# A change to a kernel

A Trainium2 kernel in raw Bass. Each change is traced through the code before it is run; then its result is given, and at the end why.

## The inputs

From the reference program:

~~~python
kernel_name = 'mk_seq_postln_d1_jaxref_r4_642d9f'
_drawn_inputs = setup_inputs
def setup_inputs(seed: int=0):
    np.random.seed(seed)
    _w = jnp.asarray
    def _L0_attn_setup():
        import jax, jax.numpy as jnp
        import numpy as np
        B, T, C, H = (4, 1024, 512, 16)
        Dh = C // H
        def _feature_map(x):
            return jax.nn.elu(x) + 1.0
        key = jax.random.key(seed)
        ks = jax.random.split(key, 7)
        s = 0.02
        return {'x': jax.random.normal(ks[0], (B, T, C), dtype=jnp.float32), 'cos': jax.random.uniform(ks[1], (T, Dh), dtype=jnp.float32), 'sin': jax.random.uniform(ks[2], (T, Dh), dtype=jnp.float32), 'Wq': jax.random.normal(ks[3], (C, C), dtype=jnp.float32) * s, 'Wk': jax.random.normal(ks[4], (C, C), dtype=jnp.float32) * s, 'Wv': jax.random.normal(ks[5], (C, C), dtype=jnp.float32) * s, 'Wo': jax.random.normal(ks[6], (C, C), dtype=jnp.float32) * s}
    _L0_attn_in = _L0_attn_setup()
    def _L0_ffn_setup():
        import jax, jax.numpy as jnp
        import numpy as np
        B, S, D, E, TOPK = (4, 512, 512, 8, 2)
        key = jax.random.key(seed)
        k1, k2, k3 = jax.random.split(key, 3)
        x = jax.random.normal(k1, (B, S, D), dtype=jnp.float32)
        gate_w = jax.random.normal(k2, (E, D), dtype=jnp.float32) * 0.02
        expert_w = jax.random.normal(k3, (E, D, D), dtype=jnp.float32) / np.sqrt(D)
        expert_b = jnp.zeros((E, D), dtype=jnp.float32)
        return {'x': x, 'gate_w': gate_w, 'expert_w': expert_w, 'expert_b': expert_b}
    _L0_ffn_in = _L0_ffn_setup()
    _d = {'L0_attn_x': _L0_attn_in['x'], 'L0_attn_cos': _L0_attn_in['cos'], 'L0_attn_sin': _L0_attn_in['sin'], 'L0_attn_Wq': _L0_attn_in['Wq'], 'L0_attn_Wk': _L0_attn_in['Wk'], 'L0_attn_Wv': _L0_attn_in['Wv'], 'L0_attn_Wo': _L0_attn_in['Wo'], 'L0_ffn_gate_w': _L0_ffn_in['gate_w'], 'L0_ffn_expert_w': _L0_ffn_in['expert_w'], 'L0_ffn_expert_b': _L0_ffn_in['expert_b']}
    _x0 = _d['L0_attn_x']
    _d['L0_attn_x'] = jax.random.normal(jax.random.fold_in(jax.random.key(seed), 1), (4, 512, 512), dtype=_x0.dtype)
    del _x0
    return _d
def setup_inputs(seed=0):
    import zlib
    import numpy as np
    out = dict(_drawn_inputs(seed))
    spreads = {'L0_ffn_expert_b': (0.0, 0.1)}
    factors = {'L0_attn_Wq': 6.525, 'L0_attn_Wk': 3.951}
    for name, (base, spread) in spreads.items():
        noise = np.random.default_rng([zlib.crc32(name.encode()), seed]).standard_normal(out[name].shape)
        drawn = base * np.exp(spread * noise) if base else spread * noise
        out[name] = jnp.asarray(drawn.astype(out[name].dtype))
    for name, factor in factors.items():
        out[name] = (out[name] * factor).astype(out[name].dtype)
    return out
~~~

## The kernel

This version passes the check below. Parts that the changes do not touch are left out, as marked.

~~~python
from contextlib import ExitStack
import concourse.bass as bass
from concourse import mybir
F32 = mybir.dt.float32
F32R = mybir.dt.float32r
I32 = mybir.dt.int32
ALU = mybir.AluOpType
ACT = mybir.ActivationFunctionType
AX_X = mybir.AxisListType.X
ds = bass.ds
P = 128
N_EXPERTS, N_TOKENS, TOP = 8, 2048, 2
# ... lines 13 to 18 stand in the diff
for _n, _w in _widths:
    COL[_n] = slice(C_END, C_END + _w)
    C_END += _w
NB, TPB = 4, 4
NT = NB * TPB
# ... lines 24 to 27 left out
CHUNKS = [_mixed] * (NB - 1) + [_last]
# ... lines 29 to 41 stand in the diff
            [("wo", c, 1), ("out", c, 2), ("xt", c, 0), ("en", d, 0)],
            [("nx", c, 1), ("tr", c, 2), ("lg", c, 0), ("en", d, 1)],
            [("wo", c, 2), ("out", c, 3), ("xt", c, 1), ("en", d, 2)],
# ... lines 45 to 51 stand in the diff
            kvs = {("K", 0): (c, 3), ("K", 1): (b, 0), ("K", 2): (b, 1), ("K", 3): (b, 2), ("Q", 0): (b, 3)}
# ... lines 53 to 57 left out
            if b == 2 and chunk[0] == "Q":
                e, k = chunk[1] // 2, chunk[1] % 2 * 2
                todo += [(n, e, k + i) for i in range(2) for n in ("eh", "el")]
# ... lines 61 to 76 stand in the diff
    HG = P // DH
    E = N_EXPERTS
    GW = P + 2
# ... lines 80 to 90 stand in the diff
        def sem(name):
            return ctx.enter_context(nc.semaphore(name))
        acc = sb("acc", [P, NT, C])
        rowT_hi = sb("rowT_hi", [P, 2, KC, P], F32R)
        rowT_lo = sb("rowT_lo", [P, 2, KC, P], F32R)
# ... lines 96 to 121 stand in the diff
        first = sb("first", [P, E])
        skip = sb("skip", [P, E])
        with ExitStack() as early:
# ... lines 125 to 138 left out
            kvbd = sb("kvbd", [P, KC, OW], F32, early)
# ... lines 140 to 153 stand in the diff
        bias_lo = sb("bias_lo", [P, C])
# ... lines 155 to 168 stand in the diff
        rank = cst[:, COL["RANK"]].rearrange("p (t e) -> p t e", e=E)
        ebase = cst[:, COL["EBASE"]].rearrange("p (t e) -> p t e", e=E)
        ps = ctx.enter_context(nc.psum_tensor("ps", [P, 8, C], F32))
        B_WO, B_KV, B_OUT, B_X1 = 2, 3, 5, 7
# ... lines 173 to 178 stand in the diff
            return 0 if m >= NT - TPB and m % 2 else B_OUT
# ... lines 180 to 182 left out
        cst_in, gate_in, x_in, bias_in = sem("cst_in"), sem("gate_in"), sem("x_in"), sem("bias_in")
# ... lines 184 to 197 stand in the diff
        ew_ready = sem("ew_ready")
        gate_hi_ready, gate_ready = sem("gate_hi_ready"), sem("gate_ready")
        proj_done, exp_done, kq_taken, kq_ready = sem("proj_done"), sem("exp_done"), sem("kq_taken"), sem("kq_ready")
        v_ready, kv_done, kvbd_ready = sem("v_ready"), sem("kv_done"), sem("kvbd_ready")
        out_done, den_ready, z_ready, attn_ready = sem("out_done"), sem("den_ready"), sem("z_ready"), sem("attn_ready")
        tr_done, attnT_hi_ready, attnT_ready = sem("tr_done"), sem("attnT_hi_ready"), sem("attnT_ready")
        wo_done, h_ready = sem("wo_done"), sem("h_ready")
        stats_ready, mv_ready, var_ready = sem("stats_ready"), sem("mv_ready"), sem("var_ready")
        rstd_ready, norm_ready, x1_ready = sem("rstd_ready"), sem("norm_ready"), sem("x1_ready")
# ... lines 207 to 218 stand in the diff
        def projected(b, kind, i):
            return NCH * b + CHUNKS[b].index((kind, i)) + 1
        def at_least(eng, semaphore, value):
            if value > 0:
                eng.wait_ge(semaphore, value)
# ... lines 224 to 230 left out
        def _(sp):
# ... lines 232 to 244 left out
                load_xT(0, i)
# ... lines 246 to 253 stand in the diff
                if name == "x":
                    load_xT(b, i)
                if name == "nx":
                    m = TPB * b + i
                    sp.wait_ge(x1_ready, m + 1)
# ... lines 259 to 269 left out
            sp.wait_ge(scattered, 16 * TOP * NT)
            def load_slots(s, q):
                if not isinstance(s, int) or s >= 2:
                    sp.wait_ge(slot_in_done[q], (s - q) * 8)
                row = sp.value_load(plan[0:1, 1, s:s + 1] if isinstance(s, int) else plan[0:1, 1, ds(s, 1)],
# ... lines 275 to 322 stand in the diff
                if name == "en":
                    enter(TPB * b + i)
# ... lines 325 to 359 stand in the diff
                tok = slice(i * P, (i + 1) * P)
# ... lines 361 to 372 left out
            def exp_of(b, kind, i):
# ... lines 374 to 376 left out
                nc.scalar.activation(exp_sb[:, n % 2, :], ps[:, at % 2, :], ACT.Exp).then_inc(exp_done, 1)
            def take_v(b, i):
                at = CHUNKS[b].index(("V", i))
                act.wait_ge(proj_done, projected(b, "V", i))
                act.wait_ge(zeroed, 2)
# ... lines 382 to 387 stand in the diff
                nc.scalar.copy(attnT_hi[:, :, :], ps[:, out_bank(m), :].rearrange("p (k t) -> p k t", k=KC))\
# ... lines 389 to 397 left out
            for name, b, i in TODO:
# ... lines 399 to 408 left out
                    expert_high(b, i)
# ... lines 410 to 418 stand in the diff
                    nc.scalar.copy(rowT_hi[:, m % 2, :, :], ps[:, B_X1, :].rearrange("p (k t) -> p k t", k=KC))\
                        .then_inc(x1T_hi_ready, 1)
                elif name == "gt" and i == 1:
                    act.wait_ge(diff_ready, b + 1)
                    nc.scalar.activation(g2[:, :], diff[:, :], ACT.Exp).then_inc(expd_ready, 1)
# ... lines 424 to 429 left out
            nc.scalar.copy(gT[:, :, :], ps[:, 5, :].rearrange("p (q t) -> p q t", q=NT // 4)).then_inc(gT_ready, 1)
            def row_high(s, q):
                act.wait_ge(rowtr_done, s + 1)
                if not isinstance(s, int) or s >= 2:
# ... lines 434 to 452 stand in the diff
            def link(ins):
                steps[0] += 1
                ins.then_inc(step, 1)
                dve.wait_ge(step, steps[0])
# ... lines 457 to 488 left out
            def take_out(m):
# ... lines 490 to 497 left out
                for c in range(2):
                    half = slice(c * 2 * P, (c + 1) * 2 * P)
                    nc.vector.tensor_tensor(
# ... lines 501 to 503 left out
                        .to_broadcast([P, 2, HG, DH]), ALU.mult).then_inc(attn_ready, 1)
            def attnT_low(m):
                dve.wait_ge(attnT_hi_ready, m + 1)
# ... lines 507 to 577 stand in the diff
            split_w(0, w_hl[:, 0], w_raw[0])
# ... lines 579 to 585 left out
            for name, b, i in TODO:
# ... lines 587 to 609 left out
                elif name == "lg":
                    dve.wait_ge(logits_done, m + 1)
                    nc.vector.tensor_reduce(logit[:, i, :], ps[:, B_X1, 0:2 * E].rearrange("p (a e) -> p e a", a=2),
                                            AX_X, ALU.add).then_inc(logits_read, 1)
                elif name == "gt":
# ... lines 615 to 621 stand in the diff
            link(nc.vector.tensor_tensor(before[:, :, :], tiles[:, :].unsqueeze(1).to_broadcast([P, E, E]),
# ... lines 623 to 642 left out
            for q in (2, 3):
                nc.vector.tensor_tensor(gate4[:, :, q * E:(q + 1) * E], gates[:, :, :],
                                        gate4[:, :, 0:E].bitcast(F32), ALU.subtract).then_inc(gate4_ready, 1)
# ... lines 646 to 648 left out
            def row_low(s, q):
# ... lines 650 to 663 stand in the diff
            link(nc.vector.tensor_scalar(bias_rows[:, :], bias_lo[:, :], is_lo, None, ALU.mult))
# ... lines 665 to 667 left out
            dve.wait_ge(x1_stored, 16 * NT)
            for t in range(NT):
                dve.wait_ge(bias_done, t + 1)
# ... lines 671 to 705 stand in the diff
                for k in range(KC):
# ... lines 707 to 710 left out
                    last = nc.tensor.matmul(bank, lhs_lo(k), rhs_hi(k), start=False, stop=(k == KC - 1))
# ... lines 712 to 769 left out
                      3 * KC if m == 0 else None).then_inc(wo_done, 1)
# ... lines 771 to 777 stand in the diff
            def logits(m):
                pe.wait_ge(x1T_ready, m + 1)
                to = ps[:, B_X1, 0:2 * E]
                for k in range(KC):
                    nc.tensor.matmul(to, rowT_hi[:, m % 2, k, :], gate_hl[:, k, :], start=(k == 0), stop=False)
# ... lines 783 to 794 stand in the diff
# ... lines 795 to 816 left out
            for q in range(NT // 4):
                last = nc.tensor.transpose(ps[:, 5, q * P:(q + 1) * P],
                                           gate4[:, 4 * q:4 * q + 4, :].rearrange("p t r -> p (t r)").bitcast(F32),
# ... lines 820 to 830 stand in the diff
                                  min_val=0, max_val=E - 1)
                pe.wait_ge(ew_ready, e * KC + KC)
                pe.wait_ge(rowT_ready, s + 1)
                if not isinstance(s, int) or s >= 2:
                    pe.wait_ge(y_used, s - 1)
                three(ps[:, q, :], lambda k: rowT_hi[:, q, k, :], lambda k: rowT_lo[:, q, k, :],
                      lambda k: ew[:, ds(e, 1), HIP, k, :], lambda k: ew[:, ds(e, 1), LOP, k, :]).then_inc(y_done, 1)
            pe.wait_ge(bias_ready, 1)
            pe.wait_ge(gT_ready, 1)
            for t in range(NT):
                at_least(pe, bias_used, t - 3)
                here = slice(t % 4 * 32, t % 4 * 32 + 32)
# ... lines 843 to 864 stand in the diff
# ... lines 865 to 867 left out
    B, T, C = x.shape
    rows = np.ascontiguousarray(x.reshape(B * T, C))
# ... lines 870 to 872 left out
    E = N_EXPERTS
    part, f32 = np.arange(P), np.float32
    consts = np.zeros((P, C_END), f32)
# ... lines 876 to 878 left out
    consts[:, COL["RANK"]] = np.tile(np.arange(E, 0, -1), 4)
    consts[:, COL["EBASE"]] = np.tile(np.arange(E) * REGION, 4)
# ... lines 881 to 883 left out
# ... lines 884 to 889 stand in the diff
        "wkT": by_block(L0_attn_Wk), "wvT": by_block(L0_attn_Wv),
        "wqT": by_block(L0_attn_Wq), "woT": by_block(L0_attn_Wo),
# ... lines 892 to 901 stand in the diff
    r = run_bass_kernel_spmd(nc, [arrays], core_ids=[0])
    return r.results[0]["out"].reshape(B, T, C)
~~~

## The check

Each version is built for the chip and then run in the instruction-level simulator with its race detector on. The run must end, and the outputs must be finite and agree with the reference within bounds. A version can fail by a data race, a semaphore race, a deadlock, NaN or inf, wrong values, a read of memory that it has not written, or a refusal by the build. The simulator fills memory that was never written with NaN and refuses most reads of bytes that still belong to an earlier tile.

## Change 1, to the kernel above

~~~diff
--- before.py
+++ after.py
@@ -13,6 +13,7 @@
 NS = TOP * N_TOKENS // P + N_EXPERTS - 1
 REGION = N_TOKENS
 TABLE = N_EXPERTS * REGION + N_EXPERTS * P
+ENTRY = 3
 _widths = [("IDENT", P), ("TRI", P), ("ONES", P), ("RANK", 4 * N_EXPERTS), ("EBASE", 4 * N_EXPERTS),
            ("BEFORE", N_EXPERTS ** 2), ("SLOT", NS), ("SLOTROW", NS), ("HI", 1), ("LO", 1), ("HALF", 2)]
 COL, C_END = {}, 0
@@ -29,13 +30,14 @@
 NCH = len(_mixed)
 KQ = [[c for c in chunks if c[0] != "V"] for chunks in CHUNKS]
 NKQ = len(KQ[0])
+GROUPS = [(0, 4), (4, 8), (8, 12), (12, 15), (15, 16)]
 def schedule():
     todo = []
     for b in range(NB):
         c, n, d = b - 1, b + 1, b - 2
         after = [
-            [("out", c, 0), ("gt", d, 0)],
-            [("gt", d, 1)],
+            [("lg", d, 3), ("gt", d, 0)],
+            [("out", c, 0), ("gt", d, 1)],
             [("tr", c, 0), ("gt", d, 2)],
             [("wo", c, 0), ("out", c, 1), ("rt", d, 0)],
             [("nx", c, 0), ("tr", c, 1)],
@@ -45,7 +47,7 @@
             [("nx", c, 2), ("tr", c, 3), ("lg", c, 1), ("en", d, 3)],
             [("wo", c, 3), ("xt", c, 2), ("x", n, 0)],
             [("nx", c, 3), ("lg", c, 2), ("x", n, 1), ("x", n, 2)],
-            [("xt", c, 3), ("x", n, 3), ("lg", c, 3)],
+            [("xt", c, 3), ("x", n, 3)],
         ]
         for chunk, steps in zip(CHUNKS[b], after):
             todo.append((chunk[0], b, chunk[1]))
@@ -61,16 +63,21 @@
     c, d = NB - 1, NB - 2
     def we(e, k):
         return [("eh", e, k), ("el", e, k)]
-    todo += [("out", c, 0), ("out", c, 1), ("gt", d, 0), ("tr", c, 0), ("tr", c, 1), ("wo", c, 0), ("gt", d, 1),
-             ("nx", c, 0), ("wo", c, 1), ("out", c, 2), ("gt", d, 2), ("rt", d, 0), ("tr", c, 2), ("xt", c, 0),
-             ("nx", c, 1), ("en", d, 0)] + we(2, 0) + we(2, 1) + [
-             ("wo", c, 2), ("out", c, 3), ("tr", c, 3), ("lg", c, 0), ("xt", c, 1), ("nx", c, 2), ("en", d, 1)] + \
-        we(2, 2) + we(2, 3) + [
-             ("wo", c, 3), ("lg", c, 1)] + we(3, 0) + we(3, 1) + [("xt", c, 2), ("nx", c, 3), ("lg", c, 2)] + \
-        we(3, 2) + we(3, 3) + [("xt", c, 3), ("en", d, 2), ("en", d, 3), ("lg", c, 3)] + [
-             ("gt", c, 0), ("gt", c, 1), ("gt", c, 2), ("rt", c, 0)] + [("en", c, t) for t in range(TPB)]
+    todo.remove(("wo", d, 3))
+    todo.remove(("nx", d, 3))
+    todo.remove(("xt", d, 3))
+    todo += [("out", c, 0), ("out", c, 1), ("wo", d, 3), ("tr", c, 0), ("tr", c, 1), ("nx", d, 3), ("wo", c, 0),
+             ("xt", d, 3), ("nx", c, 0), ("out", c, 2), ("lg", d, 3), ("wo", c, 1), ("gt", d, 0), ("tr", c, 2),
+             ("xt", c, 0), ("nx", c, 1)] + we(2, 0) + we(2, 1) + [
+             ("out", c, 3), ("gt", d, 1), ("wo", c, 2), ("tr", c, 3), ("lg", c, 0), ("xt", c, 1), ("nx", c, 2),
+             ("gt", d, 2)] + we(2, 2) + we(2, 3) + [
+             ("wo", c, 3), ("lg", c, 1), ("rt", d, 0), ("xt", c, 2)] + we(3, 0) + [
+             ("en", d, 0), ("lg", c, 2), ("gt", c, 0), ("nx", c, 3), ("gt", c, 1), ("xt", c, 3)] + we(3, 1) + [
+             ("gt", c, 2), ("en", d, 1), ("lg", c, 3), ("en", d, 2), ("en", d, 3), ("rt", c, 0)] + [
+             ("en", c, t) for t in range(3)] + [("gt", c + 1, t) for t in range(3)] + [("rt", c + 1, 0), ("en", c, 3)]
+    todo += we(3, 2) + we(3, 3)
     return todo
-def build(nc, x, xT, wkT, wvT, wqT, woT, gateT, expert_w, expert_b, consts, token_ids, out):
+def build(nc, x, xT, wkT, wvT, wqT, woT, gateT, expert_w, expert_b, consts, no_entries, entries, out):
     C = x.shape[-1]
     KC = C // P
     NH, DH = 16, 32
@@ -80,11 +87,12 @@
     OW = P + HG
     EPS = 1e-5
     HIP, LOP = 0, 1
+    RING = 4
     TODO = schedule()
     assert x.shape[0] == N_TOKENS == NT * P and expert_w.shape[0] == E and KC == 4
     x1_rows = nc.dram_tensor("x1_rows", (N_TOKENS, C), F32, kind="Internal").ap()
-    y_rows = nc.dram_tensor("y_rows", (NS * P, C), F32, kind="Internal").ap()
-    table = nc.dram_tensor("table", (TABLE, 2), I32, kind="Internal").ap()
+    y_rows = nc.dram_tensor("y_rows", (TOP * N_TOKENS + TABLE, C), F32, kind="Internal").ap()
+    table = nc.dram_tensor("table", (TABLE, ENTRY), I32, kind="Internal").ap()
     with ExitStack() as ctx:
         def sb(name, shape, dt=F32, stack=ctx):
             return stack.enter_context(nc.sbuf_tensor(name, shape, dt))
@@ -96,26 +104,26 @@
         gate_raw = sb("gate_raw", [P, KC, E])
         gate_hl = sb("gate_hl", [P, KC, 2 * E], F32R)
         cst = sb("cst", [P, C_END])
-        ids = sb("ids", [P, NT], I32)
         stats = sb("stats", [P, 6])
-        mv = sb("mv", [P, 2])
-        var_eps = sb("var_eps", [P, 1])
-        rstd = sb("rstd", [P, 1])
-        nbias = sb("nbias", [P, 1])
+        mv = sb("mv", [P, 2, 2])
+        var_eps = sb("var_eps", [P, 2])
+        rstd = sb("rstd", [P, 2])
+        nbias = sb("nbias", [P, 2])
         logit = sb("logit", [P, TPB, E])
         work = sb("work", [P, NT, E])
+        at1 = sb("at1", [P, TPB, E])
+        at2 = sb("at2", [P, TPB, E])
         one1 = sb("one1", [P, NT, E])
         one2 = sb("one2", [P, NT, E])
         chosen = sb("chosen", [P, NT, E])
         earlier = sb("earlier", [P, NT + 1, E])
-        place = sb("place", [P, NT, E])
         top1 = sb("top1", [P, TPB])
         top2 = sb("top2", [P, TPB])
-        pick = sb("pick", [P, NT])
+        pick = sb("pick", [P, TOP, TPB])
         diff = sb("diff", [P, TPB])
         g1 = sb("g1", [P, TPB])
         g2 = sb("g2", [P, TPB])
-        entry = sb("entry", [P, NT, TOP, 2], I32)
+        entry = sb("entry", [P, NT, TOP, ENTRY], I32)
         entry_at = sb("entry_at", [P, TOP, NT], I32)
         tiles_i = sb("tiles_i", [P, E], I32)
         tiles = sb("tiles", [P, E])
@@ -140,14 +148,15 @@
             attn = sb("attn", [P, 2, C], F32, early)
             attnT_hi = sb("attnT_hi", [P, KC, P], F32R, early)
             attnT_lo = sb("attnT_lo", [P, KC, P], F32R, early)
-            zeros = sb("zeros", [P, TABLE * 2 // P], I32, early)
             den = sb("den", [P, NH], F32, early)
             zden = sb("zden", [P, NH], F32, early)
         with ExitStack() as raws:
+            y_in = sb("y_in", [P, NT, TOP, C], F32, raws)
+        with ExitStack() as raws:
             ew = sb("ew", [P, E, 2, KC, C], F32R, raws)
         ew_raw = [sb(f"ew_raw{e}", [P, 2, KC, C]) for e in range(E)]
-        rows = sb("rows", [P, 2, C])
-        y_sb = sb("y_sb", [P, 2, C])
+        rows = sb("rows", [P, RING, C])
+        y_sb = sb("y_sb", [P, RING, C])
         bias_rows = sb("bias_rows", [P, C], F32R)
         bias_raw = sb("bias_raw", [P, C])
         bias_hi = sb("bias_hi", [P, C], F32R)
@@ -155,14 +164,12 @@
         gT = sb("gT", [P, NT // 4, P], F32R)
         gates = sb("gates", [P, NT, E])
         gate4 = sb("gate4", [P, NT, 4 * E], F32R)
-        y_at = sb("y_at", [P, TOP, NT], I32)
-        first_p = sb("first_p", [P, E])
         before = sb("before", [P, E, E])
         is_past = sb("is_past", [1, NS, E - 1])
         past_w = sb("past_w", [1, NS, E - 1])
         plan_f = sb("plan_f", [1, 2, NS])
         plan = sb("plan", [1, 2, NS], I32)
-        slot_in = sb("slot_in", [P, NS, 2], I32)
+        slot_in = sb("slot_in", [P, NS, ENTRY], I32)
         ident, minus_half = cst[:, COL["IDENT"]], cst[:, COL["HALF"]][:, 0:1]
         is_hi, is_lo = cst[:, COL["HI"]], cst[:, COL["LO"]]
         ones, tri = cst[:, COL["ONES"]], cst[:, COL["TRI"]]
@@ -173,6 +180,8 @@
         kv_ps = ps[:, B_KV:B_KV + 2, 0:2 * GW].rearrange("p b (g n) -> p b g n", g=2)
         kvbd_v = kvbd[:, :, :].rearrange("p (b g) n -> p b g n", g=2)
         PLACE, COUNT = slice(64, 64 + TPB * E), slice(128, 128 + E)
+        def place_bank(g):
+            return B_KV if GROUPS[g][0] >= NT - 2 * TPB else B_X1
         def bias_bank(t):
             return 2 + t % 4
         def out_bank(m):
@@ -184,14 +193,13 @@
         w_in = [sem(f"w{n}_in") for n in "kvqo"]
         xT_in = [sem(f"xT{i}_in") for i in range(TPB)]
         ew_in = [sem(f"ew{e}_in") for e in range(E)]
-        x1_stored, table_zeroed, scattered = sem("x1_stored"), sem("table_zeroed"), sem("scattered")
+        x1_stored, table_emptied, scattered = sem("x1_stored"), sem("table_emptied"), sem("scattered")
         slot_in_done = [sem("slot_in0"), sem("slot_in1")]
-        rows_in = [sem("rows_in0"), sem("rows_in1")]
-        y_stored = [sem("y_stored0"), sem("y_stored1")]
-        added = [[sem(f"added{c}_{q}") for q in range(4)] for c in range(TOP)]
-        stored = [sem("stored0"), sem("stored1")]
+        rows_in = [sem(f"rows_in{q}") for q in range(RING)]
+        y_stored = [sem(f"y_stored{q}") for q in range(RING)]
+        y_in_done = [sem(f"y_in{t}") for t in range(NT)]
+        stored = sem("stored")
         zeroed = sem("zeroed")
-        zeros_ready = sem("zeros_ready")
         xT_hi_ready, xT_ready = sem("xT_hi_ready"), sem("xT_ready")
         w_hi_ready, w_ready = sem("w_hi_ready"), sem("w_ready")
         ew_hi_ready = sem("ew_hi_ready")
@@ -207,12 +215,12 @@
         x1tr_done, x1T_hi_ready, x1T_ready = sem("x1tr_done"), sem("x1T_hi_ready"), sem("x1T_ready")
         logits_done, logits_read, step, diff_ready = sem("logits_done"), sem("logits_read"), sem("step"), sem("diff_ready")
         expd_ready, chosen_ready, place_done = sem("expd_ready"), sem("chosen_ready"), sem("place_done")
-        place_read, entry_ready, plan_ready, y_at_ready = sem("place_read"), sem("entry_ready"), sem("plan_ready"), sem("y_at_ready")
+        place_read, entry_ready, plan_ready = sem("place_read"), sem("entry_ready"), sem("plan_ready")
         gate4_ready, gtr_done, gT_ready = sem("gate4_ready"), sem("gtr_done"), sem("gT_ready")
         rowtr_done, rowT_hi_ready, rowT_ready = sem("rowtr_done"), sem("rowT_hi_ready"), sem("rowT_ready")
         y_done, y_used = sem("y_done"), sem("y_used")
         bias_hi_ready, bias_ready, bias_done, bias_used = sem("bias_hi_ready"), sem("bias_ready"), sem("bias_done"), sem("bias_used")
-        y_out = sem("y_out")
+        y_summed, y_added, y_out = sem("y_summed"), sem("y_added"), sem("y_out")
         ew_src = expert_w.rearrange("e (k p) o -> e p k o", p=P)
         def kq_number(b, kind, i):
             return KQ[b].index((kind, i)) + 1
@@ -246,8 +254,7 @@
             load_w(2, wqT, w_raw[2][:, LOP])
             load_w(3, woT, wo_raw[:, LOP])
             sp.dma_start(acc[:, :, :], x.rearrange("(t p) c -> p t c", p=P)).then_inc(x_in, 16)
-            sp.wait_ge(zeros_ready, 1)
-            sp.dma_start(table.rearrange("(p r) n -> p (r n)", p=P), zeros[:, :]).then_inc(table_zeroed, 16)
+            sp.dma_start(table, no_entries).then_inc(table_emptied, 16)
             load_expert(0)
             load_expert(1)
             for name, b, i in TODO:
@@ -275,48 +282,42 @@
                                     min_val=0, max_val=TABLE - P)
                 sp.dma_start(slot_in[:, s, :] if isinstance(s, int) else slot_in[:, ds(s, 1), :],
                              table[ds(row, P), :]).then_inc(slot_in_done[q], 16)
-            def store_y(s, q):
-                sp.wait_ge(y_used, s + 1)
-                sp.dma_start(y_rows[s * P:(s + 1) * P, :] if isinstance(s, int) else y_rows[ds(s * P, P), :],
-                             y_sb[:, q, :]).then_inc(y_stored[q], 16)
-            AHEAD = 6
-            for s in range(AHEAD):
-                load_slots(s, s % 2)
             for s in range(2):
-                store_y(s, s)
-                load_slots(s + AHEAD, s)
-            with sp.Fori(1, (NS - AHEAD - 1) // 2) as j:
+                load_slots(s, s)
+            with sp.Fori(1, NS // 2) as j:
                 for q in range(2):
-                    store_y(2 * j + q, q)
-                    load_slots(2 * j + (q + AHEAD), q)
-            for s in range(NS - AHEAD - 1, NS):
-                store_y(s, s % 2)
-                if s + AHEAD < NS:
-                    load_slots(s + AHEAD, s % 2)
+                    load_slots(2 * j + q, q)
+            load_slots(NS - 1, 0)
+            sp.wait_ge(ew_ready, E * KC)
+            sp.wait_ge(y_used, NS)
+            for q in range(RING):
+                sp.wait_ge(y_stored[q], 16 * ((NS - q + RING - 1) // RING))
+            for t in range(NT):
+                sp.dma_start(y_in[:, t, :, :], y_rows[TOP * t * P:TOP * (t + 1) * P, :]
+                             .rearrange("(p c) n -> p c n", c=TOP)).then_inc(y_in_done[t], 16)
             for t in range(NT):
                 sp.wait_ge(y_out, t + 1)
-                sp.dma_start(out[t * P:(t + 1) * P, :], y_sb[:, t % 2, :]).then_inc(stored[t % 2], 16)
-            for s in stored:
-                sp.wait_ge(s, 16 * (NT // 2))
+                sp.dma_start(out[t * P:(t + 1) * P, :], acc[:, t, :]).then_inc(stored, 16)
+            sp.wait_ge(stored, 16 * NT)
         @block.gpsimd
         def _(pool):
             pool.dma_start(cst[:, :], consts).then_inc(cst_in, 16)
             pool.dma_start(gate_raw[:, :, :], gateT).then_inc(gate_in, 16)
-            pool.dma_start(ids[:, :], token_ids).then_inc(gate_in, 16)
+            pool.dma_start(entry[:, :, :, :], entries).then_inc(gate_in, 16)
             nc.gpsimd.memset(kvbd[:, :, :], 0.0).then_inc(zeroed, 1)
             nc.gpsimd.memset(v_sb[:, :, :, :], 1.0).then_inc(zeroed, 1)
-            nc.gpsimd.memset(zeros[:, :], 0).then_inc(zeros_ready, 1)
             def power(n):
                 pool.wait_ge(var_ready, n + 1)
-                nc.gpsimd.tensor_tensor(rstd[:, :], var_eps[:, :], minus_half, ALU.pow).then_inc(rstd_ready, 1)
+                nc.gpsimd.tensor_tensor(rstd[:, n % 2:n % 2 + 1], var_eps[:, n % 2:n % 2 + 1], minus_half, ALU.pow).then_inc(rstd_ready, 1)
             def enter(t):
-                pool.wait_ge(entry_ready, t // TPB + 1)
+                group = [lo <= t < hi for lo, hi in GROUPS].index(True)
+                pool.wait_ge(entry_ready, group + 1)
                 for c in range(TOP):
                     pool.indirect_dma_start(
                         out=table, out_offset=bass.IndirectOffsetOnAxis(ap=entry_at[:, c, t:t + 1], axis=0),
                         in_=entry[:, t, c, :], in_offset=None).then_inc(scattered, 16)
             pool.wait_ge(cst_in, 16)
-            pool.wait_ge(table_zeroed, 16)
+            pool.wait_ge(table_emptied, 16)
             for name, b, i in TODO:
                 if name == "wo":
                     power(TPB * b + i)
@@ -325,35 +326,31 @@
                 if name == "el":
                     expert_low(pool, nc.gpsimd, b, i)
             pool.wait_ge(x1_stored, 16 * NT)
-            for s in range(NS):
-                if s == 4:
+            LATER = 4
+            for s in range(NS + LATER):
+                if s == LATER:
                     for k in range(KC):
                         expert_low(pool, nc.gpsimd, E - 1, k)
-                pool.wait_ge(slot_in_done[s % 2], 16 * (s // 2 + 1))
-                at_least(pool, rowtr_done, s - 1)
-                pool.indirect_dma_start(
-                    out=rows[:, s % 2, :], out_offset=None, in_=x1_rows,
-                    in_offset=bass.IndirectOffsetOnAxis(ap=slot_in[:, s, 0:1], axis=0)).then_inc(rows_in[s % 2], 16)
-            pool.wait_ge(y_at_ready, 1)
-            pool.wait_ge(bias_used, NT)
-            for s in range(2):
-                pool.wait_ge(y_stored[s], 16 * ((NS + 1 - s) // 2))
-            def add(c, t):
-                if c == 1:
-                    pool.wait_ge(added[0][t % 4], 16 * (t // 4 + 1))
-                pool.indirect_dma_start(
-                    out=acc[:, t, :], out_offset=None, in_=y_rows,
-                    in_offset=bass.IndirectOffsetOnAxis(ap=y_at[:, c, t:t + 1], axis=0),
-                    compute_op=ALU.add).then_inc(added[c][t % 4], 16)
+                if s < NS:
+                    pool.wait_ge(slot_in_done[s % 2], 16 * (s // 2 + 1))
+                    at_least(pool, rowtr_done, s - RING + 1)
+                    pool.indirect_dma_start(
+                        out=rows[:, s % RING, :], out_offset=None, in_=x1_rows,
+                        in_offset=bass.IndirectOffsetOnAxis(ap=slot_in[:, s, 0:1], axis=0))\
+                        .then_inc(rows_in[s % RING], 16)
+                if s >= LATER:
+                    z = s - LATER
+                    pool.wait_ge(y_used, z + 1)
+                    pool.indirect_dma_start(
+                        out=y_rows, out_offset=bass.IndirectOffsetOnAxis(ap=slot_in[:, z, 2:3], axis=0),
+                        in_=y_sb[:, z % RING, :], in_offset=None).then_inc(y_stored[z % RING], 16)
             for t in range(NT + 2):
                 if t < NT:
-                    add(0, t)
+                    pool.wait_ge(y_in_done[t], 16)
+                    nc.gpsimd.tensor_tensor(y_in[:, t, 0, :], y_in[:, t, 0, :], y_in[:, t, 1, :], ALU.add)\
+                        .then_inc(y_summed, 1)
                 if t >= 2:
-                    add(1, t - 2)
-                if t >= 5:
-                    power(NT + t - 5)
-            for t in range(NT - 3, NT):
-                power(NT + t)
+                    power(NT + t - 2)
         @block.scalar
         def _(act):
             def split_x(b, i):
@@ -382,6 +379,10 @@
                 at_least(act, kv_done, TPB * b + i - 1)
                 nc.scalar.copy(v_sb[:, i % 2, :, 0:P],
                                ps[:, at % 2, :].rearrange("p (g n) -> p g n", g=KC)).then_inc(v_ready, 1)
+            def normalise(n, m, ready):
+                act.wait_ge(norm_ready, n + 1)
+                nc.scalar.activation(acc[:, m, :], acc[:, m, :], ACT.Identity, bias=nbias[:, n % 2:n % 2 + 1],
+                                     scale=rstd[:, n % 2:n % 2 + 1]).then_inc(ready, 1)
             def attnT_high(m):
                 act.wait_ge(tr_done, m + 1)
                 at_least(act, wo_done, m)
@@ -410,9 +411,7 @@
                 elif name == "tr":
                     attnT_high(m)
                 elif name == "nx":
-                    act.wait_ge(norm_ready, m + 1)
-                    nc.scalar.activation(acc[:, m, :], acc[:, m, :], ACT.Identity, bias=nbias[:, :],
-                                         scale=rstd[:, :]).then_inc(x1_ready, 1)
+                    normalise(m, m, x1_ready)
                 elif name == "xt":
                     act.wait_ge(x1tr_done, m + 1)
                     at_least(act, logits_done, m - 1)
@@ -434,19 +433,15 @@
                     act.wait_ge(y_done, s - 1)
                 nc.scalar.copy(rowT_hi[:, q, :, :], ps[:, 6 + q, :].rearrange("p (k t) -> p k t", k=KC))\
                     .then_inc(rowT_hi_ready, 1)
-            for s in range(4):
+            for s in range(RING):
                 row_high(s, s % 2)
-            with act.Fori(2, NS // 2) as j:
-                row_high(2 * j, 0)
-                row_high(2 * j + 1, 1)
-            row_high(NS - 1, 0)
+            with act.Fori(1, NS // RING) as j:
+                for q in range(RING):
+                    row_high(RING * j + q, q % 2)
+            for s in range(NS // RING * RING, NS):
+                row_high(s, s % 2)
             for t in range(NT):
-                act.wait_ge(norm_ready, NT + t + 1)
-                if t < 2:
-                    act.wait_ge(y_stored[t], 16 * ((NS + 1 - t) // 2))
-                at_least(act, stored[t % 2], 16 * (t // 2))
-                nc.scalar.activation(y_sb[:, t % 2, :], acc[:, t, :], ACT.Identity, bias=nbias[:, :],
-                                     scale=rstd[:, :]).then_inc(y_out, 1)
+                normalise(NT + t, t, y_out)
         @block.vector
         def _(dve):
             steps = [0]
@@ -507,71 +502,70 @@
                 nc.vector.tensor_tensor(attnT_lo[:, :, :], ps[:, out_bank(m), :].rearrange("p (k t) -> p k t", k=KC),
                                         attnT_hi[:, :, :].bitcast(F32), ALU.subtract).then_inc(attnT_ready, 1)
             def statistics(n, a):
+                q = n % 2
                 nc.vector.bn_stats(stats[:, :], a).then_inc(stats_ready, 1)
                 dve.wait_ge(stats_ready, n + 1)
-                nc.vector.bn_aggr(mv[:, :], stats[:, :]).then_inc(mv_ready, 1)
+                nc.vector.bn_aggr(mv[:, q, :], stats[:, :]).then_inc(mv_ready, 1)
                 dve.wait_ge(mv_ready, n + 1)
-                nc.vector.tensor_scalar(var_eps[:, :], mv[:, 1:2], EPS, None, ALU.add).then_inc(var_ready, 1)
+                nc.vector.tensor_scalar(var_eps[:, q:q + 1], mv[:, q, 1:2], EPS, None, ALU.add).then_inc(var_ready, 1)
             def norm_bias(n):
+                q = n % 2
                 dve.wait_ge(rstd_ready, n + 1)
-                nc.vector.tensor_scalar(nbias[:, :], mv[:, 0:1], rstd[:, 0:1], -1.0, ALU.mult, ALU.mult)\
+                nc.vector.tensor_scalar(nbias[:, q:q + 1], mv[:, q, 0:1], rstd[:, q:q + 1], -1.0, ALU.mult, ALU.mult)\
                     .then_inc(norm_ready, 1)
             def take_wo(m):
                 dve.wait_ge(wo_done, m + 1)
                 a = acc[:, m, :]
                 nc.vector.tensor_tensor(a, ps[:, B_WO, :], a, ALU.add).then_inc(h_ready, 1)
                 dve.wait_ge(h_ready, m + 1)
-                at_least(dve, x1_ready, m)
+                at_least(dve, x1_ready, m - 1)
                 statistics(m, a)
-            def argmax(one, top):
-                w, p = work[:, 0:TPB, :], pick[:, 0:TPB]
-                link(nc.vector.tensor_reduce(top[:, :], w, AX_X, ALU.max))
-                link(nc.vector.tensor_tensor(one, w, top[:, :].unsqueeze(2).to_broadcast([P, TPB, E]), ALU.is_equal))
-                link(nc.vector.tensor_tensor(one, one, rank, ALU.mult))
+            def argmax(w, one, top, p, ranks):
+                like = [P, one.shape[1], E]
+                link(nc.vector.tensor_reduce(top, w, AX_X, ALU.max))
+                link(nc.vector.tensor_tensor(one, w, top.unsqueeze(2).to_broadcast(like), ALU.is_equal))
+                link(nc.vector.tensor_tensor(one, one, ranks, ALU.mult))
                 link(nc.vector.tensor_reduce(p, one, AX_X, ALU.max))
-                link(nc.vector.tensor_tensor(one, one, p.unsqueeze(2).to_broadcast([P, TPB, E]), ALU.is_equal))
-            def choose(b, part):
-                at = slice(TPB * b, TPB * b + TPB)
-                w, o1, o2 = work[:, 0:TPB, :], one1[:, at, :], one2[:, at, :]
+                link(nc.vector.tensor_tensor(one, one, p.unsqueeze(2).to_broadcast(like), ALU.is_equal))
+            def choose(g, part):
+                lo, hi = GROUPS[g]
+                n, at, l = hi - lo, slice(lo, hi), slice(lo % TPB, lo % TPB + hi - lo)
+                w, o1, o2, p, ranks = work[:, 0:n, :], one1[:, at, :], one2[:, at, :], pick[:, 0, 0:n], rank[:, 0:n, :]
+                t1, t2 = top1[:, 0:n], top2[:, 0:n]
                 if part == 0:
-                    dve.wait_ge(logits_read, TPB * b + TPB)
-                    link(nc.vector.tensor_copy(w, logit[:, :, :]))
-                    argmax(o1, top1)
+                    dve.wait_ge(logits_read, hi)
+                    argmax(logit[:, l, :], o1, t1, p, ranks)
                 elif part == 1:
                     link(nc.vector.tensor_scalar(w, o1, -3.0e38, None, ALU.mult))
-                    link(nc.vector.tensor_tensor(w, w, logit[:, :, :], ALU.add))
-                    argmax(o2, top2)
-                    nc.vector.tensor_tensor(diff[:, :], top2[:, :], top1[:, :], ALU.subtract).then_inc(diff_ready, 1)
+                    link(nc.vector.tensor_tensor(w, w, logit[:, l, :], ALU.add))
+                    argmax(w, o2, t2, p, ranks)
+                    nc.vector.tensor_tensor(diff[:, 0:n], t2, t1, ALU.subtract).then_inc(diff_ready, 1)
                 else:
                     nc.vector.tensor_tensor(chosen[:, at, :], o1, o2, ALU.add).then_inc(chosen_ready, 1)
-                    dve.wait_ge(chosen_ready, (TPB + 1) * b + 1)
-                    for t in range(TPB * b, TPB * b + TPB):
+                    dve.wait_ge(chosen_ready, lo + g + 1)
+                    for t in range(lo, hi):
                         nc.vector.tensor_tensor(earlier[:, t + 1, :], earlier[:, t, :], chosen[:, t, :], ALU.add)\
                             .then_inc(chosen_ready, 1)
-                        dve.wait_ge(chosen_ready, (TPB + 1) * b + 2 + t - TPB * b)
-                    dve.wait_ge(expd_ready, b + 1)
-                    link(nc.vector.tensor_scalar(g1[:, :], g2[:, :], 1.0, None, ALU.add))
-                    link(nc.vector.reciprocal(g1[:, :], g1[:, :]))
-                    link(nc.vector.tensor_tensor(g2[:, :], g2[:, :], g1[:, :], ALU.mult))
-                    for c, g in enumerate((g1, g2)):
-                        nc.vector.tensor_copy(entry[:, at, c, 1].bitcast(F32), g[:, :])
-                        last = nc.vector.tensor_copy(entry[:, at, c, 0], ids[:, at])
-                    link(last)
-            def enter(b):
-                at = slice(TPB * b, TPB * b + TPB)
-                w = work[:, 0:TPB, :]
-                dve.wait_ge(place_done, b + 1)
-                nc.vector.tensor_copy(place[:, at, :], ps[:, B_X1, PLACE].rearrange("p (t e) -> p t e", e=E))\
+                        dve.wait_ge(chosen_ready, t + g + 2)
+                    dve.wait_ge(expd_ready, g + 1)
+                    a, z = g1[:, 0:n], g2[:, 0:n]
+                    link(nc.vector.tensor_scalar(a, z, 1.0, None, ALU.add))
+                    link(nc.vector.reciprocal(a, a))
+                    nc.vector.tensor_copy(entry[:, at, 0, 1].bitcast(F32), a)
+                    link(nc.vector.tensor_tensor(entry[:, at, 1, 1].bitcast(F32), z, a, ALU.mult))
+            def enter(g):
+                lo, hi = GROUPS[g]
+                n, at = hi - lo, slice(lo, hi)
+                dve.wait_ge(place_done, g + 1)
+                nc.vector.tensor_tensor(work[:, 0:n, :], ps[:, place_bank(g), PLACE][:, 0:n * E]
+                                        .rearrange("p (t e) -> p t e", e=E), ebase[:, 0:n, :], ALU.add)\
                     .then_inc(place_read, 1)
-                dve.wait_ge(place_read, b + 1)
-                for c, one in enumerate((one1, one2)):
-                    link(nc.vector.tensor_tensor(w, place[:, at, :], ebase, ALU.add))
-                    link(nc.vector.tensor_tensor(w, w, one[:, at, :], ALU.mult))
-                    link(nc.vector.tensor_reduce(pick[:, 0:TPB], w, AX_X, ALU.add))
-                    last = nc.vector.tensor_copy(entry_at[:, c, at], pick[:, 0:TPB])
-                    if c == 0:
-                        link(last)
-                last.then_inc(entry_ready, 1)
+                dve.wait_ge(place_read, g + 1)
+                nc.vector.tensor_tensor(at1[:, 0:n, :], work[:, 0:n, :], one1[:, at, :], ALU.mult)
+                link(nc.vector.tensor_tensor(at2[:, 0:n, :], work[:, 0:n, :], one2[:, at, :], ALU.mult))
+                nc.vector.tensor_reduce(pick[:, 0, 0:n], at1[:, 0:n, :], AX_X, ALU.add)
+                link(nc.vector.tensor_reduce(pick[:, 1, 0:n], at2[:, 0:n, :], AX_X, ALU.add))
+                nc.vector.tensor_copy(entry_at[:, :, at], pick[:, :, 0:n]).then_inc(entry_ready, 1)
             dve.wait_ge(cst_in, 16)
             link(nc.vector.memset(earlier[:, 0, :], 0.0))
             split_x(0, 0)
@@ -615,7 +609,7 @@
                     choose(b, i)
                 elif name == "rt":
                     enter(b)
-            link(nc.vector.tensor_scalar(tiles_i[:, :], ps[:, B_X1, COUNT], float(P - 1), None, ALU.add))
+            link(nc.vector.tensor_scalar(tiles_i[:, :], ps[:, B_KV, COUNT], float(P - 1), None, ALU.add))
             link(nc.vector.tensor_scalar(tiles_i[:, :], tiles_i[:, :], P.bit_length() - 1, None,
                                          ALU.logical_shift_right))
             link(nc.vector.tensor_copy(tiles[:, :], tiles_i[:, :]))
@@ -650,14 +644,12 @@
                 dve.wait_ge(rowT_hi_ready, s + 1)
                 nc.vector.tensor_tensor(rowT_lo[:, q, :, :], ps[:, 6 + q, :].rearrange("p (k t) -> p k t", k=KC),
                                         rowT_hi[:, q, :, :].bitcast(F32), ALU.subtract).then_inc(rowT_ready, 1)
-            def take_y(s, q):
+            def take_y(s, q, nth):
                 dve.wait_ge(y_done, s + 1)
-                if not isinstance(s, int):
-                    dve.wait_ge(y_stored[q], 16 * ((s - q) // 2) if isinstance(s, int) else s * 8 - 8 * q)
-                elif s >= 2:
-                    dve.wait_ge(y_stored[q], 16 * (s // 2))
+                if not isinstance(s, int) or s >= RING:
+                    dve.wait_ge(y_stored[q], 16 * nth)
                 gate = slot_in[:, s, 1:2] if isinstance(s, int) else slot_in[:, ds(s, 1), 1]
-                nc.vector.tensor_scalar(y_sb[:, q, :], ps[:, q, :], gate.bitcast(F32), None, ALU.mult)\
+                nc.vector.tensor_scalar(y_sb[:, q, :], ps[:, q % 2, :], gate.bitcast(F32), None, ALU.mult)\
                     .then_inc(y_used, 1)
             dve.wait_ge(bias_hi_ready, 1)
             link(nc.vector.tensor_tensor(bias_lo[:, :], bias_raw[:, :], bias_hi[:, :].bitcast(F32), ALU.subtract))
@@ -671,35 +663,27 @@
                 nc.vector.tensor_tensor(acc[:, t, :], ps[:, bias_bank(t), :], acc[:, t, :], ALU.add)\
                     .then_inc(bias_used, 1)
             row_low(0, 0)
-            row_low(1, 1)
-            take_y(0, 0)
-            row_low(2, 0)
-            take_y(1, 1)
-            row_low(3, 1)
-            take_y(2, 0)
-            link(nc.vector.tensor_scalar(first_p[:, :], first[:, :], float(P), None, ALU.mult))
-            for c, one in enumerate((one1, one2)):
-                link(nc.vector.tensor_tensor(work[:, :, :], place[:, :, :],
-                                             first_p[:, :].unsqueeze(1).to_broadcast([P, NT, E]), ALU.add))
-                link(nc.vector.tensor_tensor(work[:, :, :], work[:, :, :], one[:, :, :], ALU.mult))
-                link(nc.vector.tensor_reduce(pick[:, :], work[:, :, :], AX_X, ALU.add))
-                last = nc.vector.tensor_copy(y_at[:, c, :], pick[:, :])
-                if c == 0:
-                    link(last)
-            last.then_inc(y_at_ready, 1)
-            with dve.Fori(2, NS // 2) as j:
-                row_low(2 * j, 0)
-                take_y(2 * j - 1, 1)
-                row_low(2 * j + 1, 1)
-                take_y(2 * j, 0)
-            row_low(NS - 1, 0)
-            take_y(NS - 2, 1)
-            take_y(NS - 1, 0)
-            for t in range(NT):
-                dve.wait_ge(added[1][t % 4], 16 * (t // 4 + 1))
-                dve.wait_ge(y_out, t) if t else dve.wait_ge(x1_ready, NT)
-                statistics(NT + t, acc[:, t, :])
-                norm_bias(NT + t)
+            for s in range(RING):
+                row_low(s + 1, (s + 1) % 2)
+                take_y(s, s, 0)
+            with dve.Fori(1, NS // RING) as j:
+                for q in range(RING):
+                    row_low(RING * j + (q + 1), (q + 1) % 2)
+                    take_y(RING * j + q, q, j)
+            for s in range(NS // RING * RING, NS):
+                if s + 1 < NS:
+                    row_low(s + 1, (s + 1) % 2)
+                take_y(s, s % RING, s // RING)
+            for t in range(NT + 1):
+                if t < NT:
+                    dve.wait_ge(y_summed, t + 1)
+                    nc.vector.tensor_tensor(acc[:, t, :], acc[:, t, :], y_in[:, t, 0, :], ALU.add).then_inc(y_added, 1)
+                    dve.wait_ge(y_added, t + 1)
+                    dve.wait_ge(x1_ready, NT)
+                    at_least(dve, y_out, t - 1)
+                    statistics(NT + t, acc[:, t, :])
+                if t:
+                    norm_bias(NT + t - 1)
         @block.tensor
         def _(pe):
             def three(bank, lhs_hi, lhs_lo, rhs_hi, rhs_lo, arrived=None):
@@ -771,7 +755,7 @@
             def turn_x1(m):
                 pe.wait_ge(x1_ready, m + 1)
                 at_least(pe, logits_read, m)
-                at_least(pe, place_read, m // TPB)
+                at_least(pe, place_read, min(m // TPB, NB - 2))
                 for k in range(KC):
                     last = nc.tensor.transpose(ps[:, B_X1, k * P:(k + 1) * P], acc[:, m, k * P:(k + 1) * P], ident)
                 last.then_inc(x1tr_done, 1)
@@ -783,12 +767,16 @@
                     last = nc.tensor.matmul(to, rowT_lo[:, m % 2, k, :], gate_hl[:, k, :], start=False,
                                             stop=(k == KC - 1))
                 last.then_inc(logits_done, 1)
-            def places(b):
-                at = slice(TPB * b, TPB * b + TPB)
-                pe.wait_ge(chosen_ready, (TPB + 1) * (b + 1))
-                to = ps[:, B_X1, PLACE]
-                if b == NB - 1:
-                    nc.tensor.matmul(ps[:, B_X1, COUNT], ones, earlier[:, NT, :], start=True, stop=True)
+            def places(g):
+                lo, hi = GROUPS[g]
+                at, bank = slice(lo, hi), place_bank(g)
+                pe.wait_ge(chosen_ready, hi + g + 1)
+                if bank != B_X1:
+                    pe.wait_ge(kvbd_ready, 2 * HG * NB)
+                    pe.wait_ge(place_read, g)
+                if g == len(GROUPS) - 1:
+                    nc.tensor.matmul(ps[:, bank, COUNT], ones, earlier[:, NT, :], start=True, stop=True)
+                to = ps[:, bank, PLACE][:, 0:(hi - lo) * E]
                 nc.tensor.matmul(to, tri, chosen[:, at, :].rearrange("p t e -> p (t e)"), start=True, stop=False)
                 nc.tensor.matmul(to, ones, earlier[:, at, :].rearrange("p t e -> p (t e)"), start=False, stop=True)\
                     .then_inc(place_done, 1)
@@ -820,11 +808,12 @@
                                            ident)
             last.then_inc(gtr_done, 1)
             def turn_rows(s, q, nth):
-                pe.wait_ge(rows_in[q], nth)
+                pe.wait_ge(rows_in[q], 16 * nth)
                 if not isinstance(s, int) or s >= 2:
                     pe.wait_ge(rowT_ready, s - 1)
                 for k in range(KC):
-                    last = nc.tensor.transpose(ps[:, 6 + q, k * P:(k + 1) * P], rows[:, q, k * P:(k + 1) * P], ident)
+                    last = nc.tensor.transpose(ps[:, 6 + q % 2, k * P:(k + 1) * P], rows[:, q, k * P:(k + 1) * P],
+                                               ident)
                 last.then_inc(rowtr_done, 1)
             def expert(s, q):
                 e = pe.value_load(plan[0:1, 0, s:s + 1] if isinstance(s, int) else plan[0:1, 0, ds(s, 1)],
@@ -843,22 +832,19 @@
                 nc.tensor.matmul(ps[:, bias_bank(t), :], gT[here, t // 4, :], bias_rows[here, :],
                                  start=True, stop=True).then_inc(bias_done, 1)
             pe.wait_ge(plan_ready, 1)
-            turn_rows(0, 0, 16)
-            turn_rows(1, 1, 16)
-            expert(0, 0)
-            turn_rows(2, 0, 32)
-            expert(1, 1)
-            turn_rows(3, 1, 32)
-            expert(2, 0)
-            with pe.Fori(2, NS // 2) as j:
-                turn_rows(2 * j, 0, 16 * j + 16)
-                expert(2 * j - 1, 1)
-                turn_rows(2 * j + 1, 1, 16 * j + 16)
-                expert(2 * j, 0)
-            turn_rows(NS - 1, 0, 16 * (NS // 2) + 16)
-            expert(NS - 2, 1)
-            expert(NS - 1, 0)
-_INS = ["x", "xT", "wkT", "wvT", "wqT", "woT", "gateT", "expert_w", "expert_b", "consts", "token_ids"]
+            turn_rows(0, 0, 1)
+            for s in range(RING):
+                turn_rows(s + 1, (s + 1) % RING, (s + 1) // RING + 1)
+                expert(s, s % 2)
+            with pe.Fori(1, NS // RING) as j:
+                for q in range(RING):
+                    turn_rows(RING * j + (q + 1), (q + 1) % RING, j + ((q + 1) // RING + 1))
+                    expert(RING * j + q, q % 2)
+            for s in range(NS // RING * RING, NS):
+                if s + 1 < NS:
+                    turn_rows(s + 1, (s + 1) % RING, (s + 1) // RING + 1)
+                expert(s, s % 2)
+_INS = ["x", "xT", "wkT", "wvT", "wqT", "woT", "gateT", "expert_w", "expert_b", "consts", "no_entries", "entries"]
 def kernel(L0_attn_x, L0_attn_cos, L0_attn_sin, L0_attn_Wq, L0_attn_Wk, L0_attn_Wv, L0_attn_Wo,
            L0_ffn_gate_w, L0_ffn_expert_w, L0_ffn_expert_b):
     import numpy as np
@@ -884,6 +870,11 @@
     consts[:, COL["HI"]] = part[:, None] // E % 2 == 0
     consts[:, COL["LO"]] = part[:, None] // E % 2 == 1
     consts[:, COL["HALF"]] = -0.5
+    no_entries = np.zeros((TABLE, ENTRY), np.int32)
+    no_entries[:, 2] = TOP * N_TOKENS + np.arange(TABLE)
+    entries = np.zeros((P, NT, TOP, ENTRY), np.int32)
+    entries[..., 0] = (np.arange(NT)[None, :] * P + part[:, None])[:, :, None]
+    entries[..., 2] = entries[..., 0] * TOP + np.arange(TOP)
     arrays = {
         "x": rows,
         "xT": np.ascontiguousarray(rows.reshape(-1, P, C // P, P).transpose(0, 3, 2, 1)).reshape(-1, P, C),
@@ -892,10 +883,11 @@
         "gateT": by_block(L0_ffn_gate_w),
         "expert_w": np.asarray(L0_ffn_expert_w), "expert_b": np.asarray(L0_ffn_expert_b),
         "consts": consts,
-        "token_ids": np.ascontiguousarray(np.arange(B * T, dtype=np.int32).reshape(-1, P).T),
+        "no_entries": no_entries,
+        "entries": entries,
     }
     nc = bacc.Bacc("TRN2", target_bir_lowering=False, num_devices=1)
-    args = [nc.dram_tensor(n, arrays[n].shape, I32 if n == "token_ids" else F32, kind="ExternalInput").ap()
+    args = [nc.dram_tensor(n, arrays[n].shape, I32 if n in ("no_entries", "entries") else F32, kind="ExternalInput").ap()
             for n in _INS]
     out = nc.dram_tensor("out", rows.shape, F32, kind="ExternalOutput").ap()
     build(nc, *args, out)
~~~

### Trace

1. The diff in order.
 - `ENTRY = 3`, `GROUPS`: table rows of three words; routing groups 4, 4, 4, 3, 1.
 - Schedule: `lg d,3` goes to the next block's first chunk; the tail is rewritten and group 4 added.
 - DRAM: `y_rows` has 4096+17408 rows; `table` is three wide.
 - SBUF: pairs for `mv`, `var_eps`, `rstd`, `nbias`; new `at1`, `at2`, `y_in`; `rows` and `y_sb` rings of 4; `place`, `ids`, `zeros`, `y_at`, `first_p` gone.
 - PSUM: `place_bank` puts groups 2 to 4 in bank 3.
 - SP: table init by DMA, slot loads, `y_in` loads, output from `acc`.
 - Pool: gathers interleaved with `y_rows` scatters, then sums and powers.
 - ACT: `normalise`, loops by 4. DVE: grouped `choose`/`enter`, loops by 4, final adds. PE: `places`, ring loops.
 - Host: `no_entries`, `entries`.

2. Does SBUF fit? `acc` 32768 plus the two `rowT` 8192 gives 40960. `gate_raw` 128, `gate_hl` 256, `cst` 594·4=2376: 43720. Statistics 64, `logit` through `earlier` 2976, small top/pick/gate tiles 112, `entry` through `skip` 640: 47512. `ew` 131072: 178584. `rows` and `y_sb` 16384: 194968. Four bias tiles 8192, `gT` 2048, `gates` 512, `gate4` 2048: 207768. `before` 256, past tiles 2184, plans 624, `slot_in` 468: 211300. The Trainium skill's SBUF page gives about 208 KiB usable, 212992 bytes. About 1.7 KB remains, more than padding of the odd sizes to 32 bytes would take. `y_in` costs nothing: its stack closes before `ew` opens.

3. Can `y_in` (64 KiB, lying on `ew` experts 0 to 3) clobber weights? SP first runs `sp.wait_ge(ew_ready, E * KC)` and `sp.wait_ge(y_used, NS)`. Weight writes are then complete, and `y_used` 39 follows `y_done` 39, the last expert matmul. Ordered.

4. Group counters. `chosen_ready` before group g is lo+g. Group 3: 15, first wait 12+3+1=16, then t=12 gives 17, t=14 gives 19; `places` waits 15+3+1=19. Group 4 ends at 21, and `places` waits 16+4+1=21. `entry_ready`, `place_done`, `place_read` and `expd_ready` rise once per group. Pool's t=15 picks group 4 and waits 5; `("rt", c + 1, 0)` precedes `("en", c, 3)`.

5. Could `logit` be overwritten before part 1 reads it? In each block `gt d,0` and `gt d,1` precede `lg c,0`; in the tail `gt d,1` precedes it also. Group 3 reads columns 0 to 2, `lg c,3` writes column 3, group 4 reads slice 3:4 after `logits_read` 16. ACT's full-width `diff` read in group 3 meets an old but written column 3, whose result is unused.

6. PSUM banks. `turn_x1` waits `place_read` min(m//4, 2): only groups 0 and 1 use bank 7, and `rt 1` precedes `xt 2,0`. Each tail `xt` follows the previous tile's `lg`, matching `at_least(pe, logits_read, m)`. In bank 3 PE waits `kvbd_ready` 2·4·4=32 and `place_read` g. The lines that raise `kvbd_ready` are left out, so its 32 cannot be counted. The count matmul is finished before the place group's `start=True`; the Trainium skill's PSUM page says that clears bits, not data, so the counts survive. DVE reads `B_KV` counts before it produces the bias operand that lets bank 3 be reused.

7. Does the moved tail deadlock? ACT at `tr c,1` (m=13) needs `wo_done` 13. PE reaches `wo c,0` without needing `nx d,3`; its m=12 operands come from `tr c,0`, earlier on ACT and DVE. ACT then does `nx d,3`, and PE's `xt d,3` stands after `wo c,0`. `take_wo(m)` needs `x1_ready` m-1: at m=12 that is 11, already reached. m=13, 14, 15 have `nx` 12, 13, 14 ahead in the list. The full waits of `out` and `load_expert` are left out.

8. Parity tiles. `statistics(12)` reuses slot 0 of n=10 only after `x1_ready` 11, when ACT has read `rstd` and `nbias` for n=10. Pool had read `var_eps` since DVE awaited `rstd_ready` 11. In the last loop `statistics(NT+t)` waits `y_out` t-1, the end of tile t-2; `norm_bias(NT+t-2)` ran one trip earlier.

9. Slot loads: Fori j=1..18 gives s=2..37, then 38. At s=2 the wait is 16, at s=38 it is 304=19·16, the increments of s=0..36. One DMA per semaphore is in flight, which meets the DMA page's warning about shared semaphores.

10. Rings. Gather s waits `rowtr_done` s-3, so row s-4 has been turned. PE: s=4, q=0 turns row 5 at nth 2; j=8, q=3 turns row 36 in ring 0 at nth 10, its tenth gather. The tail turns 37, 38 and multiplies 36 to 38. DVE's `take_y(4j+q, q, j)` awaits j stores; s=36 awaits 9·16=144. PSUM `q % 2` matches slot parity. Final store counts are 10, 10, 10, 9 for s=0..38.

11. Does Pool's scatter stall the ring? At s=4 Pool gathers row 4, then waits `y_used` 1. PE needs only rows 0 and 1 for expert 0, and DVE only `row_low(1)` before `take_y(0)`. In the middle, scatter 16 at s=20 waits `y_used` 17, which needs row 17. At s=42 the last scatter waits 39. `expert_low(7)` still runs before gather 4 and needs no later row.

12. Are all read `y_rows` written, once each? Real entries carry 2·token+choice, covering 0..4095; padding carries 4096+table index, at most 21503 of 21504 rows, with gate 0 and token 0. Regions are disjoint, so no live row is shared. `entries` shares `gate_in` at the increment `ids` had. The exact waits on it are left out, but DVE's earlier use of `ids` needed that same count.

13. Final adds: the Pool sum is on SBUF F32, legal there. DVE awaits `y_summed`, itself after SP saw `y_used` 39, later in DVE order than the bias adds. `y_added` guards `bn_stats`; Pool's power for tile t-1 comes in trip t+1 and needs only `var_ready`, so no cycle forms. Output DMAs follow `y_out`.

14. Forecast: no printed line leaves a fault. The riskiest new access is `y_in` over live weights, closed by `sp.wait_ge(y_used, NS)`. Doubt remains over the unseen `kvbd_ready` count and tail waits. A pass is expected.

Verdict before the run: it passes the check (chance of passing: 77 in 100).

### Result

The version passed the check.

## Why change 1 passed

A near version deadlocked:

~~~text
DeadlockException: Deadlock detected!
simulate(): machine quiescent with 17 timeline(s) still parked — deadlock:
  Core 0: ACT waits for PE, PE waits for DVE, DVE waits for ACT.
  The program has branches, so an instruction said to be still to come may never run.
  Core 0: ACT is stuck at I-1363 (EventSemaphore, just before kernel.py:420): x1tr_done (Sem181) is 12 and must be >= 13. PE I-4225 (Matmult, kernel.py:762) would add 1, but comes 3 instructions after I-4222, where PE is stuck; 3 more instructions would add to it.
  Core 0: PE is stuck at I-4222 (Matmult, kernel.py
~~~

From that version to this one:

~~~diff
--- before.py
+++ after.py
@@ -182,5 +182,5 @@
         PLACE, COUNT = slice(64, 64 + TPB * E), slice(128, 128 + E)
         def place_bank(g):
-            return B_KV if GROUPS[g][0] >= NT - TPB else B_X1
+            return B_KV if GROUPS[g][0] >= NT - 2 * TPB else B_X1
         def bias_bank(t):
             return 2 + t % 4
@@ -283,10 +283,8 @@
                 sp.dma_start(slot_in[:, s, :] if isinstance(s, int) else slot_in[:, ds(s, 1), :],
                              table[ds(row, P), :]).then_inc(slot_in_done[q], 16)
-            AHEAD = 6
-            for s in range(AHEAD):
-                load_slots(s, s % 2)
-            with sp.Fori(AHEAD // 2, NS // 2) as j:
+            for s in range(2):
+                load_slots(s, s)
+            with sp.Fori(1, NS // 2) as j:
                 for q in range(2):
-                    sp.wait_ge(rowtr_done, 2 * j + (q - AHEAD + 1))
                     load_slots(2 * j + q, q)
             load_slots(NS - 1, 0)
@@ -758,5 +756,5 @@
                 pe.wait_ge(x1_ready, m + 1)
                 at_least(pe, logits_read, m)
-                at_least(pe, place_read, m // TPB)
+                at_least(pe, place_read, min(m // TPB, NB - 2))
                 for k in range(KC):
                     last = nc.tensor.transpose(ps[:, B_X1, k * P:(k + 1) * P], acc[:, m, k * P:(k + 1) * P], ident)
@@ -776,6 +774,6 @@
                 if bank != B_X1:
                     pe.wait_ge(kvbd_ready, 2 * HG * NB)
+                    pe.wait_ge(place_read, g)
                 if g == len(GROUPS) - 1:
-                    pe.wait_ge(place_read, g)
                     nc.tensor.matmul(ps[:, bank, COUNT], ones, earlier[:, NT, :], start=True, stop=True)
                 to = ps[:, bank, PLACE][:, 0:(hi - lo) * E]
~~~

The place most likely to break is the moved tail. `("xt", c, 0)`, tile m=12, now stands before `("rt", d, 0)`, the step that reads group 2's places.

In the near version PE waited `at_least(pe, place_read, m // TPB)`, which is 12 // 4 = 3. The third `place_read` comes only from `enter(2)`, later in the DVE list. The message fits: ACT needs `x1tr_done` 13, PE I-4225 would supply it, and PE stands three instructions earlier at I-4222, the first of that tile's four transposes. The message says DVE waits for ACT. The semaphore is cut off; likely DVE is at the low half of `xt` 12, which needs ACT's high half.

Here `min(m // TPB, NB - 2)` asks for 2, already supplied by groups 0 and 1. The weaker wait is safe because `GROUPS[g][0] >= NT - 2 * TPB` sends group 2 (start 8) to bank 3, so tile 12's transpose in bank 7 cannot overwrite unread places. Group 3 then follows group 2 in bank 3, and `pe.wait_ge(place_read, g)` now guards every group there.

The rule comes from the code and the message: engines follow one list in order, so a wait must not need a step listed behind it that the engines can reach only once that wait is met.

On a chip. No chip run of this version is shown, and a pass in the simulator leaves that open.

The trace in hindsight. The forecast was right. Step 6 decided it: wait `min(m//4, 2)`, only groups 0 and 1 in bank 7, and `rt 1` ahead of `xt 2,0`. It closed exactly the spot where the near version hung, although it did not work through m=12 against `rt d,0`.

Recounted: 211300 bytes, 21 for group 4's `chosen_ready`, 304 for slot 38, ring counts 10, 10, 10, 9.

Steps 6, 7 and 12 rested on left-out lines: what raises `kvbd_ready` to 32, the waits of `out` and `load_expert`, the waits on `gate_in`, and the plan lines behind "no live row is shared". The pass settles these in the simulator: the run ended and the values agreed.

To carry over. When a schedule list is reordered, check for each semaphore wait that the steps supplying its count stand earlier in the list, or can be reached by every engine in the chain without that wait being met. Where a wait is loosened to allow the new order, check that the data it guarded has moved to another bank, or to another slot of a pair or ring, and is guarded there.
